# A change to a kernel

A Trainium2 kernel in Tile for eight cores. Each change is traced through the code before it is run; then its result is given, and at the end why.

## The inputs

From the reference program:

~~~python
kernel_name = 'mk_seq_postln_d1_jaxref_r8_22d9c9'
_drawn_inputs = setup_float32
def setup_float32(seed: int=0):
    np.random.seed(seed)
    _w = jnp.asarray
    def _L0_attn_setup():
        import jax, jax.numpy as jnp
        import numpy as np
        B, S, E, H, Dh = (2, 256, 128, 16, 64)
        key = jax.random.key(0)
        ks = jax.random.split(key, 8)
        w = 0.02
        return {'x': jax.random.normal(ks[0], (B, S, E), jnp.float32), 'Wq': jax.random.normal(ks[1], (H, Dh, E), jnp.float32) * w, 'bq': jax.random.normal(ks[2], (H, Dh), jnp.float32) * w, 'Wk': jax.random.normal(ks[3], (H, Dh, E), jnp.float32) * w, 'bk': jax.random.normal(ks[4], (H, Dh), jnp.float32) * w, 'Wv': jax.random.normal(ks[5], (H, Dh, E), jnp.float32) * w, 'bv': jax.random.normal(ks[6], (H, Dh), jnp.float32) * w, 'proj': jax.random.normal(ks[7], (H * Dh, E), jnp.float32) * w}
    _L0_attn_in = _L0_attn_setup()
    def _L0_ffn_setup():
        import jax, jax.numpy as jnp
        import numpy as np
        B, S, H = (2, 128, 128)
        E, I = (16, 64)
        TOP_K = 2
        N_SHARED = 2
        SCALE = 1.0
        IS = I * N_SHARED
        key = jax.random.key(0)
        ks = jax.random.split(key, 8)
        sd = 0.02
        return {'hidden_states': jax.random.normal(ks[0], (B, S, H), jnp.float32), 'gate_w': jax.random.normal(ks[1], (E, H), jnp.float32) * sd, 'w_gate': jax.random.normal(ks[2], (E, H, I), jnp.float32) * sd, 'w_up': jax.random.normal(ks[3], (E, H, I), jnp.float32) * sd, 'w_down': jax.random.normal(ks[4], (E, I, H), jnp.float32) * sd, 'ws_gate': jax.random.normal(ks[5], (H, IS), jnp.float32) * sd, 'ws_up': jax.random.normal(ks[6], (H, IS), jnp.float32) * sd, 'ws_down': jax.random.normal(ks[7], (IS, H), jnp.float32) * sd}
    _L0_ffn_in = _L0_ffn_setup()
    _d = {'L0_attn_x': _L0_attn_in['x'], 'L0_attn_Wq': _L0_attn_in['Wq'], 'L0_attn_bq': _L0_attn_in['bq'], 'L0_attn_Wk': _L0_attn_in['Wk'], 'L0_attn_bk': _L0_attn_in['bk'], 'L0_attn_Wv': _L0_attn_in['Wv'], 'L0_attn_bv': _L0_attn_in['bv'], 'L0_attn_proj': _L0_attn_in['proj'], 'L0_ffn_gate_w': _L0_ffn_in['gate_w'], 'L0_ffn_w_gate': _L0_ffn_in['w_gate'], 'L0_ffn_w_up': _L0_ffn_in['w_up'], 'L0_ffn_w_down': _L0_ffn_in['w_down'], 'L0_ffn_ws_gate': _L0_ffn_in['ws_gate'], 'L0_ffn_ws_up': _L0_ffn_in['ws_up'], 'L0_ffn_ws_down': _L0_ffn_in['ws_down']}
    _x0 = _d['L0_attn_x']
    _d['L0_attn_x'] = jax.random.normal(jax.random.fold_in(jax.random.key(0), 1), (4, 1024, 128), dtype=_x0.dtype)
    del _x0
    return _d
def setup_float32(seed=0):
    import zlib
    import numpy as np
    out = dict(_drawn_inputs(seed))
    spreads = {}
    factors = {'L0_attn_Wq': 8.0,
     'L0_attn_bq': 8.0,
     'L0_attn_Wk': 8.0,
     'L0_attn_bk': 8.0,
     'L0_attn_Wv': 8.0,
     'L0_attn_bv': 8.0,
     'L0_attn_proj': 8.0,
     'L0_ffn_gate_w': 8.0,
     'L0_ffn_w_gate': 8.0,
     'L0_ffn_w_up': 8.0,
     'L0_ffn_w_down': 8.0,
     'L0_ffn_ws_gate': 8.0,
     'L0_ffn_ws_up': 8.0,
     'L0_ffn_ws_down': 8.0}
    for name, (base, spread) in spreads.items():
        noise = np.random.default_rng([zlib.crc32(name.encode()), seed]).standard_normal(out[name].shape)
        drawn = base * np.exp(spread * noise) if base else spread * noise
        out[name] = jnp.asarray(drawn.astype(out[name].dtype))
    for name, factor in factors.items():
        out[name] = (out[name] * factor).astype(out[name].dtype)
    return out
def setup_inputs():
    return {k: jnp.asarray(v).astype(jnp.bfloat16) for k, v in setup_float32(0).items()}
~~~

## The kernel

This version passes the check below.

~~~python
import numpy as np
import concourse.bass as bass
import concourse.tile as tile
from concourse import mybir
F32 = mybir.dt.float32
BF = mybir.dt.bfloat16
ALU = mybir.AluOpType
ACTF = mybir.ActivationFunctionType
def input_shard_spec():
    return {
        "L0_attn_x": (("core_a", "core_b"), None, None),
        "L0_attn_Wq": ("hbm", None, None),
        "L0_attn_Wk": ("hbm", None, None),
        "L0_attn_Wv": ("hbm", None, None),
        "L0_attn_bq": ("hbm", None),
        "L0_attn_bv": ("hbm", None),
    }
def kernel(tc, ins, outs):
    nc = tc.nc
    out = outs[0]
    x = ins["L0_attn_x"]
    sel_np = np.zeros((128, 9, 128), np.float32)
    for c in range(8):
        sel_np[c, c, 0:64] = 1.0
        sel_np[8 + c, c, 64:128] = 1.0
    sel_np[16, 8, :] = 1.0
    sel_dr = nc.inline_tensor(sel_np, name="sel_c")
    with (
        tc.tile_pool(name="const", bufs=1) as cp,
        tc.tile_pool(name="work", bufs=2) as wp,
        tc.tile_pool(name="pp", bufs=6) as pp,
        tc.psum_pool(name="ps_s", bufs=3) as ps_s,
        tc.psum_pool(name="ps_o", bufs=2) as ps_o,
        tc.psum_pool(name="ps_m", bufs=3) as ps_m,
        tc.manual_schedule(engines={mybir.EngineType.PE, mybir.EngineType.Activation}),
    ):
        x_sb = cp.tile([128, 4, 2, 128], BF, name="x_sb")
        wq = cp.tile([64, 8, 128], BF, name="wq")
        wk = cp.tile([64, 8, 128], BF, name="wk")
        wv = cp.tile([128, 4, 128], BF, name="wv")
        bq = cp.tile([64, 8], BF, name="bq")
        bv = cp.tile([128, 4], BF, name="bv")
        ident_f = cp.tile([128, 128], F32, name="ident_f")
        ident = cp.tile([128, 128], BF, name="ident")
        xres = cp.tile([128, 4, 128], BF, name="xres")
        xres4 = cp.tile([64, 128], BF, name="xres4")
        projd = cp.tile([128, 16, 128], BF, name="projd")
        gw = cp.tile([16, 128], BF, name="gw")
        wg = cp.tile([128, 9, 128], BF, name="wg")
        wu = cp.tile([128, 9, 128], BF, name="wu")
        wd = cp.tile([128, 9, 128], BF, name="wd")
        sel = cp.tile([128, 9, 128], BF, name="sel")
        V = cp.tile([128, 8, 8, 66], BF, name="V")
        gwT = cp.tile([128, 16], BF, name="gwT")
        G = cp.tile([128, 8, 1024], BF, name="G")
        zT1 = cp.tile([64, 2, 16, 64], BF, name="zT1")
        bv1 = cp.tile([64, 2], BF, name="bv1")
        zT = cp.tile([128, 4, 16, 64], BF, name="zT")
        rl = cp.tile([128, 8, 8], F32, name="rl")
        mhalf = cp.tile([128, 1], F32, name="mhalf")
        ces = [cp.tile([128, 128], BF, name=f"ce{i}") for i in range(2)]
        xv = x[0].rearrange("(c p j) e -> p c j e", p=128, j=2)
        wqv = ins["L0_attn_Wq"].rearrange("h d e -> d h e")
        wkv = ins["L0_attn_Wk"].rearrange("h d e -> d h e")
        nc.sync.dma_start(out=x_sb[:, 0:2], in_=xv[:, 0:2])
        nc.sync.dma_start(out=wq[:, 0:4], in_=wqv[:, 0:4])
        nc.sync.dma_start(out=wk[:, 0:4], in_=wkv[:, 0:4])
        nc.sync.dma_start(out=x_sb[:, 2:4], in_=xv[:, 2:4])
        nc.sync.dma_start(out=bq[:], in_=ins["L0_attn_bq"].rearrange("h d -> d h"))
        nc.sync.dma_start(out=wk[:, 4:8], in_=wkv[:, 4:8])
        nc.sync.dma_start(
            out=wv[:], in_=ins["L0_attn_Wv"].rearrange("(c two) d e -> (two d) c e", two=2)
        )
        nc.sync.dma_start(out=wq[:, 4:8], in_=wqv[:, 4:8])
        nc.gpsimd.memset(ident_f[:], 1.0)
        nc.gpsimd.affine_select(
            out=ident[:], in_=ident_f[:], pattern=[[-1, 128]], compare_op=ALU.is_equal,
            fill=0.0, base=0, channel_multiplier=1,
        )
        nc.gpsimd.memset(mhalf[:], -0.5)
        for t in ces:
            nc.gpsimd.memset(t[:], 0.0)
            nc.gpsimd.memset(t[:, 16:17], 0.5)
        nc.sync.dma_start(
            out=bv[:], in_=ins["L0_attn_bv"].rearrange("(c two) d -> (two d) c", two=2)
        )
        nc.sync.dma_start(out=bv1[:], in_=ins["L0_attn_bv"][6:8, :].rearrange("h d -> d h"))
        pid = nc.sync.partition_id()
        hh = pid % 2
        nc.sync.dma_start(
            out=xres[:], in_=x[0][bass.ds(hh * 512, 512), :].rearrange("(k p) e -> p k e", p=128)
        )
        pr = ins["L0_attn_proj"].rearrange("(r d) e -> d r e", d=64)
        nc.sync.dma_start(
            out=xres4[:], in_=x[0][bass.ds(hh * 512 + 448, 64), :]
        )
        nc.sync.dma_start(out=projd[0:64], in_=pr)
        nc.sync.dma_start(out=projd[64:128], in_=pr)
        gwv = ins["L0_ffn_gate_w"].rearrange("(c two) h -> two c h", two=2)
        for e2 in range(2):
            nc.sync.dma_start(out=gw[8 * e2 : 8 * e2 + 8, :], in_=gwv[e2])
        for t, a, s in ((wg, "w_gate", "ws_gate"), (wu, "w_up", "ws_up")):
            nc.sync.dma_start(
                out=t[:, 0:8, :].rearrange("h c (e i) -> h (c e) i", e=2),
                in_=ins["L0_ffn_" + a].rearrange("e h i -> h e i"),
            )
            nc.sync.dma_start(out=t[:, 8, :], in_=ins["L0_ffn_" + s][:, :])
        nc.sync.dma_start(
            out=wd[:, 0:8, :],
            in_=ins["L0_ffn_w_down"].rearrange("(c two) i h -> (two i) c h", two=2),
        )
        nc.sync.dma_start(out=wd[:, 8, :], in_=ins["L0_ffn_ws_down"][:, :])
        nc.gpsimd.dma_start(out=sel[:], in_=sel_dr[:, :, :])
        xT = cp.tile([128, 1024], BF, name="xT")
        A = cp.tile([128, 8, 128], BF, name="A")
        gb = cp.tile([128, 8], BF, name="gb")
        wvT = cp.tile([128, 512], BF, name="wvT")
        def do_xT(half):
            xt_ps = ps_m.tile([128, 512], BF, tag="m", name="xt_ps")
            for k in range(4):
                nc.tensor.transpose(
                    xt_ps[:, k * 128 : (k + 1) * 128], x_sb[:, 2 * half + k // 2, k % 2, :], ident[:]
                )
            nc.vector.tensor_copy(
                xT[:, half * 512 : half * 512 + 512].rearrange("e (c p j) -> e c j p", c=2, j=2),
                xt_ps[:].rearrange("e (c j p) -> e c j p", c=2, j=2),
            )
        def do_A(half):
            a_ps = ps_m.tile([128, 2, 128], F32, tag="m", name="a_ps")
            for j in range(2):
                h = half * 2 + j
                nc.tensor.matmul(a_ps[:, j, :], wq[:, h, :], wk[:, h, :], start=True, stop=True)
            nc.scalar.copy(A[:, 2 * half : 2 * half + 2, :], a_ps[:])
        def do_gb():
            gb_ps = ps_m.tile([128, 8], F32, tag="m", name="gb_ps")
            for h in range(8):
                nc.tensor.matmul(
                    gb_ps[:, h : h + 1], wk[:, h, :], bq[:, h : h + 1], start=True, stop=True
                )
            nc.vector.tensor_copy(gb[:], gb_ps[:])
        def do_wvT():
            wv_ps = ps_m.tile([128, 512], BF, tag="m", name="wv_ps")
            for c in range(4):
                nc.tensor.transpose(wv_ps[:, c * 128 : (c + 1) * 128], wv[:, c, :], ident[:])
            nc.vector.tensor_copy(wvT[:], wv_ps[:])
        def do_gwT():
            gw_ps = ps_m.tile([128, 16], BF, tag="m", name="gw_ps")
            nc.tensor.transpose(gw_ps[:], gw[:], ident[0:16, 0:16])
            nc.vector.tensor_copy(gwT[:], gw_ps[:])
        def do_G(h, hf):
            g_ps = ps_m.tile([128, 512], F32, tag="m", name="g_ps")
            nc.tensor.matmul(
                g_ps[:], A[:, h, :], xT[:, hf * 512 : (hf + 1) * 512], start=True, stop=True
            )
            nc.scalar.copy(G[:, h, hf * 512 : (hf + 1) * 512], g_ps[:])
        def do_c(half):
            c_ps = ps_m.tile([128, 4, 8], F32, tag="m", name="c_ps")
            for k in range(4):
                kt = 4 * half + k
                nc.tensor.matmul(
                    c_ps[:, k, :], xT[:, kt * 128 : (kt + 1) * 128], gb[:], start=True, stop=True
                )
            nc.scalar.activation(
                V[:, 4 * half : 4 * half + 4, :, 64], c_ps[:], ACTF.Exp, scale=0.125
            )
        def do_V(kt):
            v_ps = ps_m.tile([128, 8, 64], F32, tag="m", name="v_ps")
            nc.tensor.matmul(v_ps[:], xT[:, kt * 128 : (kt + 1) * 128], wvT[:], start=True, stop=True)
            nc.vector.tensor_tensor(
                V[:, kt, :, 0:64], v_ps[:], V[:, kt, :, 64:65].to_broadcast([128, 8, 64]), op=ALU.mult
            )
        blocks = [(st, kt) for st in range(8) for kt in range(st + 1)]
        units = [
            ((2 * p, 2 * p + 1), 2 * p + a, blocks[4 * g : 4 * g + 4])
            for p in range(3) for g in range(9) for a in range(2)
        ] + [((h,), h, blocks[4 * g : 4 * g + 4]) for h in (6, 7) for g in range(9)]
        pts = {}
        otile = {}
        pending = []
        cur = [0]
        zt_left = {}
        done = {}
        def qk(i):
            _, h, bl = units[i]
            s_ps = ps_s.tile([128, 512], F32, tag="s", name="s_ps")
            for j, (st, kt) in enumerate(bl):
                nc.tensor.matmul(
                    s_ps[:, j * 128 : (j + 1) * 128],
                    xT[:, kt * 128 : (kt + 1) * 128],
                    G[:, h, st * 128 : (st + 1) * 128],
                    start=True, stop=True,
                )
            pt = pp.tile([128, 512], BF, tag="p", name="pt")
            nc.scalar.activation(pt[:], s_ps[:], ACTF.Exp, scale=0.125)
            for j, (st, kt) in enumerate(bl):
                if st == kt:
                    sl = pt[:, j * 128 : (j + 1) * 128]
                    nc.gpsimd.affine_select(
                        out=sl, in_=sl, pattern=[[1, 128]], compare_op=ALU.is_ge,
                        fill=0.0, base=0, channel_multiplier=-1,
                    )
            pts[i] = pt
        def pv(i):
            hs, h, bl = units[i]
            a = hs.index(h)
            na = len(hs)
            pt = pts.pop(i)
            for j, (st, kt) in enumerate(bl):
                q = st // 2
                first = a == 0 and st % 2 == 0 and kt == 0
                last = a == na - 1 and st % 2 == 1 and kt == st
                if first:
                    otile[hs, q] = ps_o.tile([128, 2, na, 65], F32, tag="o", name="o_ps")
                nc.tensor.matmul(
                    otile[hs, q][:, st % 2, a, :],
                    pt[:, j * 128 : (j + 1) * 128],
                    V[:, kt, h, 0:65],
                    start=first, stop=last, skip_group_check=True,
                )
                if last:
                    finish(hs, q)
        def finish(hs, q):
            na = len(hs)
            h0 = hs[0]
            o_ps = otile.pop((hs, q))
            r = rl[:, 2 * q : 2 * q + 2, h0 : h0 + na]
            nc.vector.reciprocal(r, o_ps[:, :, :, 64])
            z = wp.tile([128, 2, na, 64], BF, name=f"z{na}", bufs=4)
            nc.vector.tensor_tensor(
                z[:], o_ps[:, :, :, 0:64],
                r.unsqueeze(3).to_broadcast([128, 2, na, 64]), op=ALU.mult,
            )
            w = 64 * na
            bvs = bv[:, h0 // 2 : h0 // 2 + 1] if na == 2 else bv1[:, h0 - 6 : h0 - 5]
            def tr():
                zt_ps = ps_m.tile([w, 256], BF, tag="m", name="zt_ps")
                for s in range(2):
                    nc.tensor.transpose(
                        zt_ps[:, s * 128 : (s + 1) * 128],
                        z[:, s, :, :].rearrange("p a d -> p (a d)"), ident[:],
                    )
                dst = zT[:, h0 // 2] if na == 2 else zT1[:, h0 - 6]
                nc.vector.tensor_scalar(
                    dst[:, :, 16 * q : 16 * q + 16].rearrange("q r i -> q i r"),
                    zt_ps[:].rearrange("q (i r) -> q i r", r=16),
                    bvs, 0.125, op0=ALU.add, op1=ALU.mult,
                )
                zt_left[hs] = zt_left.get(hs, 4) - 1
                if zt_left[hs] == 0:
                    done["zt", hs] = cur[0]
            pending.append((cur[0] + 3, tr))
        def layernorm_coef(src, n):
            st6 = wp.tile([n, 6], F32, name=f"st6_{n}")
            mv = wp.tile([n, 2], F32, name=f"mv{n}")
            ve = wp.tile([n, 1], F32, name=f"ve{n}")
            rstd = wp.tile([n, 1], F32, name=f"rstd{n}")
            nc.vector.bn_stats(st6[:], src)
            nc.vector.bn_aggr(mv[:], st6[:])
            nc.vector.tensor_scalar_add(ve[:], mv[:, 1:2], 1e-5)
            nc.gpsimd.tensor_tensor(rstd[:], ve[:], mhalf[0:n, :], op=ALU.pow)
            return mv, rstd
        class Moe:
            def __init__(self, t, hs):
                self.t, self.hs = t, hs
                self.n = n = 64 * len(hs)
                self.nc4 = 512 // n
                self.hp = wp.tile([n, 128], F32, name=f"hp{n}")
                self.m3 = wp.tile([128, 9, n], BF, name=f"m3_{n}")
                self.m2 = {}
                self.th = {}
                self.gp = {}
            def y(self):
                na, n = len(self.hs), self.n
                y_ps = [ps_m.tile([128, 128], F32, tag="m", name="y_ps") for _ in range(na)]
                for r in range(16):
                    for a in range(na):
                        sl = slice(64 * a, 64 * a + 64)
                        src = zT[sl, self.hs[0] // 2, r, :] if na == 2 else zT1[:, self.hs[0] - 6, r, :]
                        nc.tensor.matmul(
                            y_ps[a][sl, :], src, projd[sl, r, :], start=(r == 0), stop=(r == 15)
                        )
                for a in range(na):
                    sl = slice(64 * a, 64 * a + 64)
                    res = xres4[:] if self.hs == (7,) else xres[sl, self.hs[0] // 2, :]
                    nc.vector.tensor_tensor(self.hp[sl, :], y_ps[a][sl, :], res, op=ALU.add)
                mv, rstd = layernorm_coef(self.hp[:], n)
                self.hb = wp.tile([n, 128], BF, name=f"hb{n}")
                nc.vector.tensor_scalar(
                    self.hb[:], self.hp[:], mv[:, 0:1], rstd[:], op0=ALU.subtract, op1=ALU.mult
                )
                self.h = wp.tile([n, 128], F32, name=f"h{n}")
                nc.gpsimd.tensor_scalar(
                    self.h[:], self.hp[:], mv[:, 0:1], rstd[:], op0=ALU.subtract, op1=ALU.mult
                )
            def ht(self):
                n = self.n
                ht_ps = ps_m.tile([128, n], BF, tag="m", name="ht_ps")
                nc.tensor.transpose(ht_ps[:], self.hb[:], ident[0:n, 0:n])
                self.hT = wp.tile([128, n], BF, name=f"hT{n}")
                nc.vector.tensor_copy(self.hT[:], ht_ps[:])
            def lg(self):
                n = self.n
                lg = ps_m.tile([n, 16], F32, tag="m", name="lg")
                nc.tensor.matmul(lg[:], self.hT[:], gwT[:], start=True, stop=True)
                m8 = wp.tile([n, 8], F32, name=f"m8_{n}")
                nc.vector.max(m8[:], lg[:])
                nm = wp.tile([n, 1], F32, name=f"nm{n}")
                nc.vector.tensor_scalar_mul(nm[:], m8[:, 0:1], -1.0)
                ex = wp.tile([n, 16], F32, name=f"ex{n}")
                ssum = wp.tile([n, 1], F32, name=f"ssum{n}")
                nc.scalar.activation(ex[:], lg[:], ACTF.Exp, bias=nm[:], accum_out=ssum[:])
                msk = wp.tile([n, 16], F32, name=f"msk{n}")
                nc.vector.scalar_tensor_tensor(
                    msk[:], lg[:], m8[:, 1:2], ex[:], op0=ALU.is_ge, op1=ALU.mult
                )
                rs = wp.tile([n, 1], F32, name=f"rs{n}")
                nc.vector.reciprocal(rs[:], ssum[:])
                self.ce = ces[self.t % 2]
                nc.vector.tensor_scalar(
                    self.ce[0:n, 0:16], msk[:], rs[:], 0.5, op0=ALU.mult, op1=ALU.mult
                )
            def ct(self):
                n = self.n
                ct_ps = ps_m.tile([128, n], BF, tag="m", name="ct_ps")
                nc.tensor.transpose(ct_ps[:], self.ce[0:n, :], ident[0:n, 0:n])
                self.cT = wp.tile([128, n], BF, name=f"cT{n}")
                nc.vector.tensor_copy(self.cT[:], ct_ps[:])
            def g(self, k):
                n, m = self.n, self.nc4
                self.gp[k] = ps_m.tile([128, m, n], F32, tag="m", name="gp")
                for j in range(m):
                    nc.tensor.matmul(self.gp[k][:, j, :], wg[:, m * k + j, :], self.hT[:], start=True, stop=True)
                self.th[k] = wp.tile([128, m, n], F32, name=f"th{n}")
                nc.scalar.activation(self.th[k][:], self.gp[k][:], ACTF.Tanh, scale=0.5)
            def u(self, k):
                n, m = self.n, self.nc4
                up = ps_m.tile([128, m, n], F32, tag="m", name="up")
                for j in range(m):
                    nc.tensor.matmul(up[:, j, :], wu[:, m * k + j, :], self.hT[:], start=True, stop=True)
                m1 = wp.tile([128, m, n], BF, name=f"m1_{n}")
                nc.vector.scalar_tensor_tensor(
                    m1[:], self.th[k][:], 1.0, self.gp[k][:], op0=ALU.add, op1=ALU.mult
                )
                self.m2[k] = wp.tile([128, m, n], BF, name=f"m2_{n}_{k}")
                nc.vector.tensor_tensor(self.m2[k][:], m1[:], up[:], op=ALU.mult)
            def cb(self, k):
                n, m = self.n, self.nc4
                cb = ps_m.tile([128, m, n], F32, tag="m", name="cb")
                for j in range(m):
                    nc.tensor.matmul(cb[:, j, :], sel[:, m * k + j, :], self.cT[:], start=True, stop=True)
                nc.vector.tensor_tensor(
                    self.m3[:, m * k : m * k + m, :], self.m2[k][:], cb[:], op=ALU.mult
                )
            def gu8(self):
                n = self.n
                gp = ps_m.tile([128, 2, n], F32, tag="m", name="gu8")
                nc.tensor.matmul(gp[:, 0, :], wg[:, 8, :], self.hT[:], start=True, stop=True)
                nc.tensor.matmul(gp[:, 1, :], wu[:, 8, :], self.hT[:], start=True, stop=True)
                th = wp.tile([128, n], F32, name=f"th8_{n}")
                nc.scalar.activation(th[:], gp[:, 0, :], ACTF.Tanh, scale=0.5)
                m1 = wp.tile([128, n], BF, name=f"m18_{n}")
                nc.vector.scalar_tensor_tensor(m1[:], th[:], 1.0, gp[:, 0, :], op0=ALU.add, op1=ALU.mult)
                nc.vector.scalar_tensor_tensor(
                    self.m3[:, 8, :], m1[:], 0.5, gp[:, 1, :], op0=ALU.mult, op1=ALU.mult
                )
            def f(self):
                n = self.n
                f_ps = ps_m.tile([n, 128], F32, tag="m", name="f_ps")
                order = [8] + list(range(8))
                for k, c in enumerate(order):
                    nc.tensor.matmul(f_ps[:], self.m3[:, c, :], wd[:, c, :], start=(k == 0), stop=(k == 8))
                o2 = wp.tile([n, 128], F32, name=f"o2_{n}")
                nc.vector.tensor_tensor(o2[:], f_ps[:], self.h[:], op=ALU.add)
                mv2, rstd2 = layernorm_coef(o2[:], n)
                outsb = cp.tile([n, 128], BF, name=f"outsb{self.t}")
                nc.vector.tensor_scalar(
                    outsb[:], o2[:], mv2[:, 0:1], rstd2[:], op0=ALU.subtract, op1=ALU.mult
                )
                recv = cp.tile([n, 8, 128], BF, name=f"recv{self.t}")
                with tc.collective(
                    replica_groups=[list(range(8))], shared_outs=[recv[:]], sems=1
                ) as cc:
                    (rs_,) = cc.sems
                    inc = cc.remote_dma_broadcast_einops(
                        recv[:], outsb[:], remote_sem=rs_, repeat="R p f -> S p R f"
                    )
                    cc.wait_inc(rs_, inc, acquire=[recv[:]])
                ov = out.rearrange("b s e -> (b s) e").rearrange("(r t) e -> t r e", r=8)
                r0 = 64 * self.hs[0]
                nc.sync.dma_start(out=ov[r0 : r0 + n], in_=recv[:])
        do_xT(0)
        do_A(0)
        do_xT(1)
        do_G(0, 0)
        do_G(1, 0)
        do_A(1)
        do_gb()
        slots = {}
        def at(i, fn, *args):
            slots.setdefault(i, []).append((fn, args))
        for kt, k in ((2, 0), (3, 2), (4, 4), (5, 6), (6, 9), (7, 11)):
            at(k, do_V, kt)
        at(0, do_G, 0, 1)
        at(1, do_G, 1, 1)
        at(5, do_A, 2)
        at(6, do_A, 3)
        for i, h, hf in (
            (8, 2, 0), (10, 2, 1), (12, 3, 0), (13, 3, 1),
            (20, 4, 0), (23, 4, 1), (24, 5, 0), (25, 5, 1),
            (38, 6, 0), (41, 6, 1), (45, 7, 0), (47, 7, 1),
        ):
            at(i, do_G, h, hf)
        at(15, do_gwT)
        jobs = []
        TILES = [(0, 1), (2, 3), (4, 5), (6,), (7,)]
        for t, hs in enumerate(TILES):
            J = lambda name, deps, cost, *args, t=t: jobs.append(
                ((t, name, *args), name, args, t, [((d if d[0] == "zt" else (t, *d)), lag) for d, lag in deps], cost)
            )
            J("y", [(("zt", hs), 2)], 1.2)
            J("ht", [(("y",), 6)], 0.1)
            J("lg", [(("ht",), 2)], 0.1)
            ks = range(2 if len(hs) == 2 else 1)
            for k in ks:
                J("g", [(("ht",), 2)] + ([(("u", k - 1), 2)] if k else []), 0.3, k)
                J("u", [(("g", k), 1)], 0.3, k)
            J("gu8", [(("u", ks[-1]), 1)], 0.15)
            J("ct", [(("lg",), 5)], 0.1)
            for k in ks:
                J("cb", [(("ct",), 2), (("u", k), 2)] + ([(("cb", k - 1), 1)] if k else []), 0.3, k)
            J("f", [(("cb", ks[-1]), 3), (("gu8",), 3)], 0.6)
        moes = {}
        def run_job(job):
            key, name, args, t, deps, cost = job
            if t not in moes:
                moes[t] = Moe(t, TILES[t])
            getattr(moes[t], name)(*args)
            done[key] = cur[0]
            jobs.remove(job)
        N = len(units)
        qk(0)
        do_wvT()
        qk(1)
        do_c(0)
        do_c(1)
        do_V(0)
        qk(2)
        do_V(1)
        for i in range(N):
            cur[0] = i
            if i + 3 < N:
                qk(i + 3)
            budget = 0.35
            while pending and pending[0][0] <= i:
                pending.pop(0)[1]()
                budget -= 0.15
            for fn, args in slots.get(i, []):
                fn(*args)
                budget -= 0.2
            for job in list(jobs):
                if budget > 0 and all(d in done and done[d] + lag <= i for d, lag in job[4]):
                    run_job(job)
                    budget -= job[5]
            pv(i)
        for _, fn in pending:
            fn()
        while jobs:
            for job in list(jobs):
                if all(d in done for d, lag in job[4]):
                    run_job(job)
~~~

## The check

Each version is built for the chip and then run in the instruction-level simulator with its race detector on. The run must end, and the outputs must be finite and agree with the reference within bounds. A version can fail by a data race, a semaphore race, a deadlock, NaN or inf, wrong values, a read of memory that it has not written, or a refusal by the build. The simulator fills memory that was never written with NaN and refuses most reads of bytes that still belong to an earlier tile. Tile gives a tile its slot at its first write; tiles of one tag take their slots in the order in which the code first writes them, while other ready work may be reordered; a deadlock over slots is found when the kernel is built.

## Change 1, to the kernel above

~~~diff
--- before.py
+++ after.py
@@ -32,7 +32,7 @@
         tc.psum_pool(name="ps_s", bufs=3) as ps_s,
         tc.psum_pool(name="ps_o", bufs=2) as ps_o,
         tc.psum_pool(name="ps_m", bufs=3) as ps_m,
-        tc.manual_schedule(engines={mybir.EngineType.PE, mybir.EngineType.Activation}),
+        tc.manual_schedule(engines={mybir.EngineType.PE, mybir.EngineType.Activation, mybir.EngineType.DVE}),
     ):
         x_sb = cp.tile([128, 4, 2, 128], BF, name="x_sb")
         wq = cp.tile([64, 8, 128], BF, name="wq")
@@ -279,11 +279,17 @@
                         nc.tensor.matmul(
                             y_ps[a][sl, :], src, projd[sl, r, :], start=(r == 0), stop=(r == 15)
                         )
+                self.y_ps = y_ps
+            def hp_(self):
+                na, n, y_ps = len(self.hs), self.n, self.y_ps
                 for a in range(na):
                     sl = slice(64 * a, 64 * a + 64)
                     res = xres4[:] if self.hs == (7,) else xres[sl, self.hs[0] // 2, :]
                     nc.vector.tensor_tensor(self.hp[sl, :], y_ps[a][sl, :], res, op=ALU.add)
-                mv, rstd = layernorm_coef(self.hp[:], n)
+                self.c1 = layernorm_coef(self.hp[:], n)
+            def hb_(self):
+                n = self.n
+                mv, rstd = self.c1
                 self.hb = wp.tile([n, 128], BF, name=f"hb{n}")
                 nc.vector.tensor_scalar(
                     self.hb[:], self.hp[:], mv[:, 0:1], rstd[:], op0=ALU.subtract, op1=ALU.mult
@@ -296,19 +302,30 @@
                 n = self.n
                 ht_ps = ps_m.tile([128, n], BF, tag="m", name="ht_ps")
                 nc.tensor.transpose(ht_ps[:], self.hb[:], ident[0:n, 0:n])
-                self.hT = wp.tile([128, n], BF, name=f"hT{n}")
-                nc.vector.tensor_copy(self.hT[:], ht_ps[:])
+                self.ht_ps = ht_ps
+            def htc(self):
+                self.hT = wp.tile([128, self.n], BF, name=f"hT{self.n}")
+                nc.vector.tensor_copy(self.hT[:], self.ht_ps[:])
             def lg(self):
                 n = self.n
                 lg = ps_m.tile([n, 16], F32, tag="m", name="lg")
                 nc.tensor.matmul(lg[:], self.hT[:], gwT[:], start=True, stop=True)
+                self.lgp = lg
+            def lgm(self):
+                n, lg = self.n, self.lgp
                 m8 = wp.tile([n, 8], F32, name=f"m8_{n}")
                 nc.vector.max(m8[:], lg[:])
                 nm = wp.tile([n, 1], F32, name=f"nm{n}")
                 nc.vector.tensor_scalar_mul(nm[:], m8[:, 0:1], -1.0)
+                self.m8, self.nm = m8, nm
+            def lge(self):
+                n, lg, nm = self.n, self.lgp, self.nm
                 ex = wp.tile([n, 16], F32, name=f"ex{n}")
                 ssum = wp.tile([n, 1], F32, name=f"ssum{n}")
                 nc.scalar.activation(ex[:], lg[:], ACTF.Exp, bias=nm[:], accum_out=ssum[:])
+                self.ex, self.ssum = ex, ssum
+            def lgc(self):
+                n, lg, m8, ex, ssum = self.n, self.lgp, self.m8, self.ex, self.ssum
                 msk = wp.tile([n, 16], F32, name=f"msk{n}")
                 nc.vector.scalar_tensor_tensor(
                     msk[:], lg[:], m8[:, 1:2], ex[:], op0=ALU.is_ge, op1=ALU.mult
@@ -323,8 +340,10 @@
                 n = self.n
                 ct_ps = ps_m.tile([128, n], BF, tag="m", name="ct_ps")
                 nc.tensor.transpose(ct_ps[:], self.ce[0:n, :], ident[0:n, 0:n])
-                self.cT = wp.tile([128, n], BF, name=f"cT{n}")
-                nc.vector.tensor_copy(self.cT[:], ct_ps[:])
+                self.ct_ps = ct_ps
+            def ctc(self):
+                self.cT = wp.tile([128, self.n], BF, name=f"cT{self.n}")
+                nc.vector.tensor_copy(self.cT[:], self.ct_ps[:])
             def g(self, k):
                 n, m = self.n, self.nc4
                 self.gp[k] = ps_m.tile([128, m, n], F32, tag="m", name="gp")
@@ -337,6 +356,9 @@
                 up = ps_m.tile([128, m, n], F32, tag="m", name="up")
                 for j in range(m):
                     nc.tensor.matmul(up[:, j, :], wu[:, m * k + j, :], self.hT[:], start=True, stop=True)
+                self.up = up
+            def m12(self, k):
+                n, m, up = self.n, self.nc4, self.up
                 m1 = wp.tile([128, m, n], BF, name=f"m1_{n}")
                 nc.vector.scalar_tensor_tensor(
                     m1[:], self.th[k][:], 1.0, self.gp[k][:], op0=ALU.add, op1=ALU.mult
@@ -348,6 +370,9 @@
                 cb = ps_m.tile([128, m, n], F32, tag="m", name="cb")
                 for j in range(m):
                     nc.tensor.matmul(cb[:, j, :], sel[:, m * k + j, :], self.cT[:], start=True, stop=True)
+                self.cbp = cb
+            def m3_(self, k):
+                m, cb = self.nc4, self.cbp
                 nc.vector.tensor_tensor(
                     self.m3[:, m * k : m * k + m, :], self.m2[k][:], cb[:], op=ALU.mult
                 )
@@ -358,6 +383,9 @@
                 nc.tensor.matmul(gp[:, 1, :], wu[:, 8, :], self.hT[:], start=True, stop=True)
                 th = wp.tile([128, n], F32, name=f"th8_{n}")
                 nc.scalar.activation(th[:], gp[:, 0, :], ACTF.Tanh, scale=0.5)
+                self.gp8, self.th8 = gp, th
+            def m8_(self):
+                n, gp, th = self.n, self.gp8, self.th8
                 m1 = wp.tile([128, n], BF, name=f"m18_{n}")
                 nc.vector.scalar_tensor_tensor(m1[:], th[:], 1.0, gp[:, 0, :], op0=ALU.add, op1=ALU.mult)
                 nc.vector.scalar_tensor_tensor(
@@ -369,9 +397,15 @@
                 order = [8] + list(range(8))
                 for k, c in enumerate(order):
                     nc.tensor.matmul(f_ps[:], self.m3[:, c, :], wd[:, c, :], start=(k == 0), stop=(k == 8))
+                self.f_ps = f_ps
+            def o2_(self):
+                n, f_ps = self.n, self.f_ps
                 o2 = wp.tile([n, 128], F32, name=f"o2_{n}")
                 nc.vector.tensor_tensor(o2[:], f_ps[:], self.h[:], op=ALU.add)
-                mv2, rstd2 = layernorm_coef(o2[:], n)
+                self.o2, self.c2 = o2, layernorm_coef(o2[:], n)
+            def fin(self):
+                n, o2 = self.n, self.o2
+                mv2, rstd2 = self.c2
                 outsb = cp.tile([n, 128], BF, name=f"outsb{self.t}")
                 nc.vector.tensor_scalar(
                     outsb[:], o2[:], mv2[:, 0:1], rstd2[:], op0=ALU.subtract, op1=ALU.mult
@@ -417,18 +451,31 @@
             J = lambda name, deps, cost, *args, t=t: jobs.append(
                 ((t, name, *args), name, args, t, [((d if d[0] == "zt" else (t, *d)), lag) for d, lag in deps], cost)
             )
+            ks = range(2 if len(hs) == 2 else 1)
+            kl = ks[-1]
             J("y", [(("zt", hs), 2)], 1.2)
-            J("ht", [(("y",), 6)], 0.1)
-            J("lg", [(("ht",), 2)], 0.1)
-            ks = range(2 if len(hs) == 2 else 1)
+            J("hp_", [(("y",), 2)], 0)
+            J("hb_", [(("hp_",), 3)], 0)
+            J("ht", [(("hb_",), 1)], 0.1)
+            J("htc", [(("ht",), 1)], 0)
+            J("lg", [(("htc",), 1)], 0.1)
+            J("lgm", [(("lg",), 1)], 0)
+            J("lge", [(("lgm",), 1)], 0)
+            J("lgc", [(("lge",), 2)], 0)
+            J("ct", [(("lgc",), 1)], 0.1)
+            J("ctc", [(("ct",), 1)], 0)
             for k in ks:
-                J("g", [(("ht",), 2)] + ([(("u", k - 1), 2)] if k else []), 0.3, k)
+                J("g", [(("htc",), 1)] + ([(("m12", k - 1), 0)] if k else []), 0.3, k)
                 J("u", [(("g", k), 1)], 0.3, k)
-            J("gu8", [(("u", ks[-1]), 1)], 0.15)
-            J("ct", [(("lg",), 5)], 0.1)
+                J("m12", [(("u", k), 1), (("g", k), 2)], 0, k)
+            J("gu8", [(("m12", kl), 0)], 0.15)
+            J("m8_", [(("gu8",), 2)], 0)
             for k in ks:
-                J("cb", [(("ct",), 2), (("u", k), 2)] + ([(("cb", k - 1), 1)] if k else []), 0.3, k)
-            J("f", [(("cb", ks[-1]), 3), (("gu8",), 3)], 0.6)
+                J("cb", [(("ctc",), 1), (("m12", k), 1)] + ([(("m3_", k - 1), 0)] if k else []), 0.3, k)
+                J("m3_", [(("cb", k), 1)], 0, k)
+            J("f", [(("m3_", kl), 1), (("m8_",), 1)], 0.6)
+            J("o2_", [(("f",), 1)], 0)
+            J("fin", [(("o2_",), 3)], 0)
         moes = {}
         def run_job(job):
             key, name, args, t, deps, cost = job
@@ -446,25 +493,23 @@
         do_V(0)
         qk(2)
         do_V(1)
-        for i in range(N):
+        for i in range(N + 200):
             cur[0] = i
             if i + 3 < N:
                 qk(i + 3)
-            budget = 0.35
+            budget = 0.35 if i < N else 2.0
             while pending and pending[0][0] <= i:
                 pending.pop(0)[1]()
                 budget -= 0.15
             for fn, args in slots.get(i, []):
                 fn(*args)
                 budget -= 0.2
+            dve = 2
             for job in list(jobs):
-                if budget > 0 and all(d in done and done[d] + lag <= i for d, lag in job[4]):
+                free = job[5] == 0
+                if (budget > 0 or free) and all(d in done and done[d] + lag <= i for d, lag in job[4]):
                     run_job(job)
                     budget -= job[5]
-            pv(i)
-        for _, fn in pending:
-            fn()
-        while jobs:
-            for job in list(jobs):
-                if all(d in done for d, lag in job[4]):
-                    run_job(job)
+            if i < N:
+                pv(i)
+        assert not jobs and not pending
~~~

### Trace

1. Hunks in order.
 - `manual_schedule(engines=...)`: DVE joins PE and Activation.
 - `y` keeps its matmuls. `hp_` takes the residual add and layernorm coefficients; `hb_` takes the normalisations. The two `y_ps` tiles (tag "m") now live from job to job.
 - `ht`/`htc`, `lg`/`lgm`/`lge`/`lgc`, `ct`/`ctc`: each PSUM producer is split from its readers, and the tile is kept on `self`.
 - `u`/`m12`, `cb`/`m3_`, `gu8`/`m8_`, `f`/`o2_`/`fin`: the same split.
 - Job table: new names and lags; reader jobs cost 0.
 - Main loop: `range(N + 200)`, zero-cost jobs run without budget, `pv` runs only for `i < N`, and the drain loops become an assert. `dve = 2` is unused.

2. New names. `self.y_ps`, `self.c1`, `self.ht_ps`, `self.lgp`, `self.m8`, `self.nm`, `self.ex`, `self.ssum`, `self.ct_ps`, `self.up`, `self.cbp`, `self.gp8`, `self.th8`, `self.f_ps`, `self.o2` and `self.c2` are each set in a job that the reader lists, directly or through a chain, as a dependency. `self.up` has a single name: is it overwritten by `u(1)` before `m12(0)`? `g(1)` needs `("m12", 0)` and `u(1)` needs `g(1)`, so it is not. `self.cbp` is guarded likewise, by `("m3_", k - 1)` in `cb`. The method `m8_` and the attribute `m8` differ. Operands and engines are those of the old code.

3. PSUM budget. Pools ps_s 3, ps_o 2 and ps_m 3 make eight tiles of one bank each, and the Trainium skill's PSUM page gives 8 banks per partition. So tag "m" has exactly three slots, shared by `xt_ps`, `g_ps`, `zt_ps`, `y_ps`, `ht_ps`, `lg`, `gp`, `up`, `cb` and the rest. Previously most of these tiles had their readers coded in the job that wrote them; only `gp` spanned two jobs. The question now is whether all three slots can be held by tiles whose last reader is coded later, at a point where a fourth is first written.

4. When `tr` runs. `blocks` has 36 entries, in 9 groups of 4. Query group q ends at block 2, 9, 20 and 35, hence in groups 0, 2, 5 and 8. For pair p the unit is `18p + 2g + a`, with a = 1 for the last head. Pair 0 finishes at units 1, 5, 11, 17, and `pending.append((cur[0] + 3, tr))` puts its `tr` at i = 4, 8, 14, 20. Pair 1 finishes at 19, 23, 29, 35, so its `tr` runs at 22, 26, 32, 38. `done["zt", (0, 1)]` is therefore 20.

5. Jobs of tile 0, first trips.
 - i = 22: `tr` first (budget 0.35 - 0.15 = 0.20), then `y` (zt + 2 = 22), budget -1.0. Two "m" tiles are held.
 - i = 23: slot `do_G(4, 1)` takes the third slot, freed by `nc.scalar.copy`.
 - i = 24: `do_G(5, 0)`, then `hp_` (y + 2). With any free slot usable, the third serves again. Were slots strictly rotated, this G would wait for `hp_`, whose DVE predecessors (`finish` from `pv(23)` and earlier) need only PE work that precedes this G. That closes without a cycle.
 - i = 25: `do_G(5, 1)`, with no job due. i = 26: `tr`.
 - i = 27: `hb_` (24 + 3).
 - i = 28: `ht`; one tile held. i = 29: `htc` frees it. `pv(29)` then runs `finish` for pair 1, q = 2, which queues `tr` for 32.

6. Middle trips, no slot entries or pending entries due at 30 or 31.
 - i = 30: `lg` (htc + 1 = 30), budget 0.25, first-writes the `lg` tile. `g(0)` is also due (`("htc",), 1`), budget -0.05, and first-writes `gp`. Held: `lg`, `gp`.
 - i = 31: `lgm` runs (DVE reads `lg`). `lge` needs lgm + 1 = 32. `u(0)` is due (g + 1 = 31) with budget 0.35 and first-writes `up`. `m12(0)` needs u + 1 = 32 and g + 2 = 32, so it is not due. Held: `lg` (last reader `lgc`, i = 34), `gp` and `up` (last reader `m12`, i = 32). All three slots are held.

7. i = 32. The loop runs `qk(35)`, then `while pending and pending[0][0] <= i`, and only afterwards the job list. So `tr` is coded before `m12(0)` and before `lge`. `tr` first-writes `zt_ps` from ps_m tag "m", a fourth tile. Its transposes on PE need a slot. The candidates are:
 - `gp` or `up`: released once `m12(0)` has run on DVE;
 - `lg`: released once `lge` (ACT) and `lgc` (DVE, i = 34) have run.
 
 Right after the transposes, `tr` codes `nc.vector.tensor_scalar(... zt_ps[:] ...)` on DVE, and `m12(0)` follows it in DVE code order.

8. Does something on DVE let `m12(0)` overtake that `tensor_scalar`? The changed `manual_schedule` names `mybir.EngineType.DVE`, so DVE keeps code order as PE and Activation did. The Trainium skill's TensorE page calls the ACT and DVE queues strict FIFO, so the hardware does not reorder either. The `tensor_scalar` waits for the transposes, the transposes wait for a slot, and every slot waits for a DVE instruction behind the `tensor_scalar`. The cycle is closed: PE (`zt_ps`) → slot → DVE `m12`/`lgc` → DVE `tensor_scalar` → PE (`zt_ps`). Before the change DVE was not in the set, and `up`, `lg` and their readers were coded together.

9. Could PE escape by taking a different bank? Tag "m" has `bufs=3`, and the other five banks belong to ps_s and ps_o. Could `y` have been later, shifting everything? Its budget at i = 22 is 0.20 > 0, it stands first in the list, and all later lags are fixed numbers. The schedule is plain Python, so the collision at 32 is certain in code order.

10. Remaining places. The tail has 200 extra trips with budget 2.0; zt for the last tile is done at i = 74, so the jobs should empty well before 272 and the assert holds. `nm` and `ssum` have two buffers per name in `wp`. Nothing here is met earlier than step 7.

11. Weighing. The slot cycle at i = 32 is fixed by the code and lies in the first MoE tile. A deadlock over slots is found when the kernel is built, so it precedes any numeric or race fault. The remaining doubt is that the body of `manual_schedule` is not printed; if it allowed DVE to run `m12` ahead, the cycle would open. The forecast is a deadlock.

Verdict before the run: it deadlocks (chance of passing: 6 in 100).

### Result

The version deadlocked.

~~~text
concourse.bass_interp.DeadlockException: Deadlock detected!
Tile zt_ps_832 (needed by I-833, InstMatmult from kernel.py::238) is waiting for a slot of tag 'm' of pool 'ps_m' (bufs=3); all of that tag's slots are held by gp_792, lg_790, up_815.
If the tiles on a line above must be live at the same time, raise bufs= for their tag or give some of them another tag.
Core 0, ins I-834, InstMatmult from kernel.py::238 deadlocked waiting for instruction I-833, InstMatmult from kernel.py::238 to start in instruction I-834
Core 0, ins I-835, InstTensorScalarPtr from kernel.py::243 deadlocked waiting for instruction I-833, InstMatmult from kernel.py::238 to complete in instruction I-835
Core 0, ins I-835, InstTensorScalarPtr from kernel.py::243 deadlocked waiting for instruction I-834, InstMatmult from kernel.py::238 to complete in instruction I-835
Core 0, ins I-840, InstTensorScalarPtr from kernel.py::363 deadlocked waiting for instruction I-835, InstTensorScalarPtr from kernel.py::243 to start in instruction I-840
Core 0, ins I-842, InstTensorTensor from kernel.py::367 deadlocked waiting for instruction I-840, InstTensorScalarPtr from kernel.py::363 to complete in instruction I-842
Core 0, ins I-844, InstMatmult from kernel.py::351 deadlocked waiting for instruction I-833, InstMatmult from kernel.py::238 to start in instruction I-844
Core 0, ins I-844, InstMatmult from kernel.py::351 deadlocked waiting for instruction I-834, InstMatmult from kernel.py::238 to start in instruction I-844
Core 0, ins I-845, InstMatmult from kernel.py::351 deadlocked waiting for instruction I-844, InstMatmult from kernel.py::351 to start in instruction I-845
Core 0, ins I-846, InstMatmult from kernel.py::351 deadlocked waiting for instruction I-844, InstMatm
~~~

## Trying a fix

Steps 6 to 8 found this fault. At trip 32 `zt_ps_832` is the fourth tile of tag 'm'; `gp_792` and `up_815` wait for `m12` (I-840), `lg_790` for `lgc`, all coded behind DVE's I-835. This repair always leaves one of the three slots to `tr` and `do_G`, and never takes a tile whose release needs another slot that may be refused.

~~~diff
--- before.py
+++ after.py
@@ -478,4 +478,12 @@
             J("fin", [(("o2_",), 3)], 0)
         moes = {}
+        held = [0]
+        step = {
+            "ht": 1, "htc": -1, "lg": 1, "lgc": -1, "ct": 1, "ctc": -1, "g": 2, "m12": -2,
+            "gu8": 1, "m8_": -1, "cb": 1, "m3_": -1, "f": 1, "o2_": -1,
+        }
+        def delta(job):
+            na = len(TILES[job[3]])
+            return {"y": na, "hp_": -na}.get(job[1], step.get(job[1], 0))
         def run_job(job):
             key, name, args, t, deps, cost = job
@@ -484,4 +492,5 @@
             getattr(moes[t], name)(*args)
             done[key] = cur[0]
+            held[0] += delta(job)
             jobs.remove(job)
         N = len(units)
@@ -508,5 +517,5 @@
             for job in list(jobs):
                 free = job[5] == 0
-                if (budget > 0 or free) and all(d in done and done[d] + lag <= i for d, lag in job[4]):
+                if (budget > 0 or free) and held[0] + delta(job) <= 2 and all(d in done and done[d] + lag <= i for d, lag in job[4]):
                     run_job(job)
                     budget -= job[5]
~~~

At most two 'm' tiles stay open between jobs, and `g` reserves the slot of its `up` too, so each new tile finds a slot whose readers are already coded. The delay is the new risk: recounted, `g(0)` moves from 30 to 34, `o2_` of tile 0 to 47 before `hb_` of tile 2 at 66, so two `wp` buffers suffice, and the jobs empty before trip 272. A fault hidden behind the first remains possible but looks unlikely. Chance of passing: 88 in 100.

The patched version passed the check.

The pass confirms that with at most two 'm' tiles open between jobs the build orders the instructions and the outputs agree; the patched version was not run on a chip. The patch cures the fault and keeps every split job and DVE in code order. In return `g` waits until no 'm' tile is left open between jobs, so `g(0)` moves from 30 to 34. No run tested the two-slot reservation of `g` alone.

## Why change 1 failed

Rule (shown by the message, arithmetic from the code): a `ps_m` tile keeps its slot until its last reader has run. When all slots of the tag are held, the last readers of their tiles must not all be coded behind the reader of the tile that waits for a slot, on an engine held to code order. Before the change, `lg` and `up` were read in the job that wrote them, only `gp` spanned two jobs, and DVE was not in the `manual_schedule` set.

On a chip. The build stops while the instructions are being ordered, so no program exists and nothing reaches a chip.

The trace in hindsight. The forecast of the trace was right. Steps 6 to 8 decided it and hold on a recount, as do `tr` at 22, 26, 32, 38 and `y` at 22, which the message does not print. Step 11's doubt, "if it allowed DVE to run `m12` ahead", rested on the unprinted body of `manual_schedule`; the message's wait of one DVE instruction for the other to start settles it. Step 10's view that the assert holds stands: Tile orders the instructions when its context exits, after the kernel's Python and its assert have run, and the patched version keeps the same 200 extra trips and passes.

To carry over. When a change splits a PSUM producer from its readers into later jobs and also fixes the readers' engine to code order, count per trip the tiles of each tag still awaiting a reader. Check that no further tile of that tag is first written while all slots are held by tiles whose last readers are coded behind that tile's own reader on that engine, or depend on an instruction that is.
